# A change to a kernel

A Trainium2 kernel in raw Bass. Each change is traced through the code before it is run; then its result is given, and at the end why.

## The inputs

From the reference program:

~~~python
kernel_name = 'mk_gnn_preln_d4_gnn_r64_3d1b52'
~~~

The reference program's inputs, by name, type and shape:

~~~text
x: float32 [100000, 64]
src: int32 [50000]
dst: int32 [50000]
edge_attr_64: float32 [50000, 64]
L0_gnn_W3: float32 [128, 64]
L0_gnn_b3: float32 [128]
L0_gnn_W4: float32 [64, 128]
L0_gnn_b4: float32 [64]
L1_gnn_W: float32 [64, 64]
L1_gnn_b: float32 [64]
L1_gnn_eps: float32 []
L2_gnn_attn_w: float32 [1, 128]
L2_gnn_temp: float32 [9]
~~~

## The kernel

This version passes the check below. Parts that the changes do not touch are left out, as marked.

~~~python
_N, _E, _D = 100000, 50000, 64
def _build(nc, x, src, dst, edge_attr, W3, b3, W4, b4, W1, b1, eps, attn_w, temp, out):
    import math
    from contextlib import ExitStack
    import concourse.bass as bass
    from concourse import mybir
    f32, f16, i32 = mybir.dt.float32, mybir.dt.float16, mybir.dt.int32
    ALU = mybir.AluOpType
    ACT = mybir.ActivationFunctionType
    AXX = mybir.AxisListType.X
    ds = bass.ds
    P = 128
    N, E, D = _N, _E, _D
    HID = W3.shape[0]
    CH = 14
    NCH = 28
    COLS = CH * NCH
# ... lines 18 to 23 left out
    AW = D + 3
    REG = EP + 1
# ... lines 26 to 37 left out
    K3 = 10
# ... lines 39 to 41 left out
    with ctx:
        def sb(name, shape, dt=f32):
            return ctx.enter_context(nc.sbuf_tensor(name, shape, dt))
        def sem(name):
            return ctx.enter_context(nc.semaphore(name))
        def dram(name, shape, dt=f32):
            return nc.dram_tensor(name, shape, dt, kind="Internal").ap()
        KINDS = "abcde"
# ... lines 50 to 52 left out
        alt_d = dram("alt_d", [REG, AW])
# ... lines 54 to 71 left out
        idxC = sb("idxC", [P, COLS], i32)
# ... lines 73 to 80 left out
        after = sb("after", [P, COLS])
# ... lines 82 to 128 left out
        G = sb("G", [P, 2, CH, AW])
# ... lines 130 to 164 left out
        turns = sb("turns", [1, 2, 16], i32)
# ... lines 166 to 198 left out
        edge_slot = [spare[:, :, :], G[:, 1, :, 0:D]]
# ... lines 200 to 204 left out
        row_d = [rowsD, G[:, 0, :, :]]
# ... lines 206 to 244 left out
        widest_loaded = sem("widest_loaded")
        order_ready = sem("order_ready")
        x_gathered = [sem("x_gathered0"), sem("x_gathered1")]
# ... lines 248 to 254 stand in the diff
        own_loaded = [sem("own_loaded0"), sem("own_loaded1")]
        attr_gathered = [sem("attr_gathered0"), sem("attr_gathered1")]
# ... lines 257 to 302 left out
        dead_stored = sem("dead_stored")
        early_ready = sem("early_ready")
        early_stored = sem("early_stored")
        class Reached:
            def __init__(self, eng, name, start=0):
                self.eng, self.reg = eng, eng.alloc_register(name)
                eng.reg_mov(self.reg, start)
            def more(self, n):
                self.eng.reg_add(self.reg, self.reg, n)
                return self.reg
            def skip(self, n):
                self.eng.reg_add(self.reg, self.reg, n)
        FIRST = 1
        sp_waited, pool_waited, pe_waited = sem("sp_waited"), sem("pool_waited"), sem("pe_waited")
        def cols(t, c, n=CH):
            return t[:, ds(c * n, n)]
        def seats(table, first, c):
            return table[first:first + EP, :].rearrange("(p j) f -> p j f", p=P)[:, ds(c * CH, CH), :]
        def seat_rows(k, c):
            return seats(tab, SEAT0 + KINDS.index(k) % 2 * EP, c)
        def node_rows(k, first):
            rows = tab[ds(first * NK, NK * TILE), :].rearrange("(p j k) f -> p j k f", p=P, k=NK)
            return rows[:, :, KINDS.index(k), :]
        def nodes(table, first):
            return table[ds(first, TILE), :].rearrange("(p j) f -> p j f", p=P)
# ... lines 328 to 333 left out
        HALF_CH = CH // 2
        PIECES = [[(0, CH)], [(0, HALF_CH), (HALF_CH, CH)]]
        PARTS = [(0, 5), (5, 10), (10, CH)]
        SPLIT = NCH - K3
# ... lines 338 to 343 stand in the diff
        assert TAIL0 + sum(TAIL) == SPLIT
        staged = dram("staged", [P, DEAD, NK * D])
        whole = tab[0:NK * N, :].rearrange("(n k) f -> n (k f)", k=NK)
        WIDE = HALF_CH
        wide_rows = [wide_block[:, n * WIDE * NK * D:(n + 1) * WIDE * NK * D].rearrange("p (j f) -> p j f", j=WIDE)
                     for n in (0, 1)]
        def staged_rows(k, c):
            at = KINDS.index(k) * D
            return staged[:, ds(c * CH, CH), at:at + D]
# ... lines 353 to 357 left out
        def _(sp):
# ... lines 359 to 387 left out
            for t, z in ((even_d, ZERO), (alt_d, ZERO), (even_e, ZERO), (alt_e, ZERO)):
                sp.dma_start(t[z:z + 1, :], zrow[:, 0:t.shape[1]]).then_inc(zeros_stored, 16)
            def load_tiles(first, last):
                with sp.Fori(first, last) as i:
# ... lines 392 to 408 left out
            def store_edges(c, s):
                sp.wait_ge(edges_gathered[s], r_eg[s].more(16 * CH))
                sp.sem_inc(sp_waited, 1)
                sp.dma_start(seats(attr, 0, c), edge_slot[s]).then_inc(edges_stored[s], 16)
# ... lines 413 to 427 left out
            def load_staged(k, c, s):
# ... lines 429 to 431 left out
                sp.dma_start(G[:, s, :, 0:D], staged_rows(k, c)).then_inc(staged_loaded[s], 16)
            for n, k in enumerate("abc"):
# ... lines 434 to 448 left out
                def load_own(c, s, late=False):
# ... lines 450 to 453 left out
                    if k == "c" and not late:
                        sp.dma_start(ea[:, s, :, :], seats(attr, 0, c)).then_inc(ea_loaded[s], 16)
# ... lines 456 to 459 left out
                if k == "a":
                    for m in range(K3):
                        for h in (0, 1):
                            sp.wait_ge(staged_some[h], 16 * WIDE * (m + 1))
                            at = m * CH + h * WIDE
                            sp.dma_start(staged[:, at:at + WIDE, :], wide_rows[h]).then_inc(staged_stored[h], 16)
# ... lines 466 to 470 left out
                else:
                    sp.wait_ge(staged_ready, K3 + n)
# ... lines 473 to 479 left out
            sp.wait_ge(staged_ready, K3 + 3)
# ... lines 481 to 493 left out
            for n in range(K3):
                sp.wait_ge(dead_ready, n + 1)
                sp.dma_start(seats(alt_e, 0, SPLIT + (n - 1) % K3), dead_rows[(n - 1) % K3]).then_inc(dead_stored, 16)
        @block.gpsimd
        def _(pool):
# ... lines 499 to 511 left out
            def gather(to, table, index, s):
                pool.indirect_dma_start(to, None, table, bass.IndirectOffsetOnAxis(ap=index, axis=0),
                                        bounds_check=bound, oob_is_err=False).then_inc(s, 16)
# ... lines 515 to 604 left out
            def attr_rows(c):
# ... lines 606 to 611 left out
                for h in (0, 1):
                    at = c * CH + h * half
                    pool.wait_ge(attr_gathered[h], 16 * half * (c + 1))
                    pool.dma_start(attr.rearrange("(p j) f -> p j f", p=P)[:, at:at + half, :],
                                   G[:, 1, h * half:h * half + half, 0:D]).then_inc(attr_stored[h], 16)
# ... lines 617 to 621 left out
            for c in range(NCH):
                if c >= 2:
                    pool.wait_ge(x_gathered[c % 2], 16 * CH * (c // 2))
                for j in range(c * CH, c * CH + CH):
                    gather(X[:, j, :], x, dst_gat[:, j:j + 1], x_gathered[c % 2])
            gather(X[:, FC, :], x, fidx[:, F_DST:F_DST + 1], x_front)
# ... lines 628 to 635 left out
            def edge_rows(c, s):
                last_row(edge_attr)
                for j in range(CH):
                    gather(edge_slot[s][:, j, :], edge_attr, eidx[:, c * CH + j:c * CH + j + 1], edges_gathered[s])
# ... lines 640 to 646 left out
            def refill(k, c):
                pool.tensor_copy(idxs[:, 0, :], idxA[:, ds(c * CH + EARLY, CH)]).then_inc(pool_step, 1)
# ... lines 649 to 651 left out
                for j in range(CH):
                    gather(spare[:, j, :], tab, idxs[:, 0, j:j + 1], refilled)
# ... lines 654 to 658 left out
            def refill_all(k):
                many = pool.value_load(againI[0:1, 1:2], min_val=0, max_val=1)
                with pool.If(many > 0):
                    with pool.Fori(0, K3) as c:
# ... lines 663 to 665 left out
            def stage_rows():
                many = pool.value_load(againI[0:1, 1:2], min_val=0, max_val=1)
                for m in range(K3):
                    last_row(whole)
                    for h in (0, 1):
# ... lines 671 to 673 left out
                        for j in range(WIDE):
                            at = m * CH + h * WIDE + j
                            gather(wide_rows[h][:, j, :], whole, idxD[:, at:at + 1], staged_some[h])
                    with pool.If(many > 0):
# ... lines 678 to 683 left out
            def tail_rows(first, n):
                last_row(edge_attr)
                for c in range(first, first + n):
# ... lines 687 to 689 left out
                    for j in range(CH):
                        gather(ea[:, s, j, :], edge_attr, eidx[:, c * CH + j:c * CH + j + 1], tail_gathered)
                    pool.wait_ge(tail_gathered, 16 * CH * (sum(tails) + 1))
                    tails[s] += 1
                    pool.dma_start(seats(attr, 0, c), ea[:, s, :, :]).then_inc(tail_stored[s], 16)
            def sweep(k):
# ... lines 696 to 698 left out
                for c in range(SPLIT):
# ... lines 700 to 702 left out
                    r_used[s].skip(1)
                    pool.wait_ge(raw_stored[s], r_raw[s].reg)
# ... lines 705 to 711 stand in the diff
                    for c in range(SPLIT, NCH):
                        s = c % 2
# ... lines 714 to 716 left out
                        for j in range(CH):
                            gather(ea[:, s, j, :], edge_attr, eidx[:, c * CH + j:c * CH + j + 1], edges_late[s])
                for s in (0, 1):
                    if k != "c":
                        r_used[s].skip(K3 // 2)
                    r_raw[s].skip(16 * (K3 // 2))
# ... lines 723 to 743 stand in the diff
                    pool.sem_inc(pool_waited, 1)
                last_row(table)
                gather(tcar[:, 0:W], table, fidx[:, last:last + 1], f_gathered)
                gather(FR[:, 0, 0:W], table, fidx[:, at:at + 1], f_gathered)
            def front_rows(table, col, frm, wait=True):
                pool.wait_ge(f_ready, r_fr.more(1))
                pool.sem_inc(pool_waited, 1)
                last_row(table)
                scatter(table, fidx[:, col:col + 1], frm, f_stored)
# ... lines 753 to 781 left out
            def attention_end(to):
                front_sums(to, F_SEAT, F_TSEAT, AW)
                front_rows(to, F_SEAT_W, FR[:, 0, :], False)
# ... lines 785 to 787 left out
            attention_end(alt_d)
            with pool.Fori(1, K2 // 2) as n:
                for table, to, k in ((alt_d, even_d, 2 * n), (even_d, alt_d, 2 * n + 1)):
                    narrow_sweep(table, k, AW, gathered, gathered_rest)
                    attention_end(to)
            narrow_sweep(alt_d, K2, AW, gathered, gathered_rest)
# ... lines 794 to 799 left out
            r_es = Reached(pool, "pool_es", 16 * CH * K3)
# ... lines 801 to 807 left out
            def last_step(table, to, k):
                narrow_sweep(table, k, D, gathered3, gathered3_rest, WP)
                early_rows(0, CH - 4)
                pool.wait_ge(dead_stored, 16 * K3)
                pool.sem_inc(pool_waited, 1)
                front_sums(to, F_SEAT, F_TSEAT, D)
                early_rows(CH - 4, CH)
                front_rows(to, F_SEAT_W, FR[:, 0, 0:D], False)
# ... lines 816 to 818 left out
            with pool.Fori(1, K3 // 2) as n:
                last_step(alt_e, even_e, 2 * n)
                last_step(even_e, alt_e, 2 * n + 1)
            last_step(alt_e, even_e, K3)
# ... lines 823 to 828 left out
            with pool.Fori(1, K3 + 1) as k:
                again = pool.value_load(againI[0:1, ds(k, 1)], min_val=0, max_val=1)
                with pool.If(again > 0):
                    pool.tensor_copy(rowsA[:, :, :], X[:, ds(COLS - k * CH, CH), :])
                    pool.tensor_copy(idxs[:, 0, :], dst_out[:, ds(COLS - k * CH, CH)]).then_inc(pool_step, 1)
# ... lines 834 to 842 left out
        def _(act):
# ... lines 844 to 874 left out
            def store_rows(to, frm, s):
                act.wait_ge(rows_ready, r_rows.more(1))
                act.dma_start(to, frm).then_inc(s, 16)
            def store_raw(to, s, W):
                act.wait_ge(raw_ready, r_raw.more(1))
                act.dma_start(to, G[:, s, :, 0:W]).then_inc(raw_stored[s], 16)
# ... lines 881 to 918 left out
            def rows_b(s, first):
                conv_rows(s)
                act.dma_start(node_rows("b", first), row_be[s][:, :, :]).then_inc(dense_stored["b"][s], 16)
            def store_e(s, first):
                act.wait_ge(rows_ready, r_rows.more(1))
                act.dma_start(nodes(out, first), xout[:, s, :, :]).then_inc(out_stored[s], 16)
                act.dma_start(node_rows("e", first), row_be[s][:, :, :]).then_inc(dense_stored["e"][s], 16)
# ... lines 926 to 928 left out
            def dense_half(s, now, before, o, other):
# ... lines 930 to 941 left out
                rows_c(s, now)
# ... lines 943 to 973 left out
            def seat_pass(k, rows):
                r_to = [Reached(act, f"act_pass_{k}{s}", FIRST) for s in (0, 1)]
                def scaled_rows(c, s):
# ... lines 977 to 979 left out
                    part = X[:, ds(c * CH, CH), :]
# ... lines 981 to 997 left out
            def raw_and_hidden(c, s, before=None):
                store_raw(seats(raw, 0, c), s, D)
# ... lines 1000 to 1010 left out
            with act.Fori(0, NCH // 2) as i:
                for s in (0, 1):
                    store_raw(seats(raw, 0, 2 * i + s), s, D)
# ... lines 1014 to 1016 left out
            def raw_and_turn(c, s):
                store_raw(seats(raw, 0, c), s, D)
# ... lines 1019 to 1027 left out
                rows_of_d(2 * i + 1)
            raw_and_turn(NCH - 1, 1)
            rows_of_d(NCH - 2)
# ... lines 1031 to 1038 stand in the diff
                exps()
                if not last:
                    turn_copy(CH, TR_OF[1 - s])
                store_raw(seats(alt_d, 0, c), s, AW)
            def step_end():
                act.wait_ge(dif_ready, r_dif.more(1))
                nc.scalar.activation(ET[0:AW, :, :], DT[0:AW, :, :], ACT.Exp).then_inc(exp_ready, 1)
                act.wait_ge(dif_ready, r_dif.more(1))
# ... lines 1047 to 1060 stand in the diff
                    staged_chunk(2 * i + s, s)
            staged_chunk(NCH - 2, 0)
            staged_chunk(NCH - 1, 1, True)
            step_end()
            with act.Fori(1, K2 // 2) as n:
                step_d(even_d, 2 * n)
                step_d(alt_d, 2 * n + 1)
            step_d(even_d, K2)
# ... lines 1069 to 1078 stand in the diff
        @block.tensor
        def _(pe):
            r_rows = Reached(pe, "pe_rows")
# ... lines 1082 to 1112 left out
            def linear(rows, R, T=TR, w=w1T):
                turn(rows, R, T)
                for r in range(R):
                    h = r % 2
                    at = h * 512 + r // 2 * D
                    last = nc.tensor.matmul(T[:, at:at + D], hT[h * D:(h + 1) * D, r // 2, :],
                                            w[h * D:(h + 1) * D, :], start=True, stop=True)
                last.then_inc(conv_ready, 1)
            def turn_one(to, frm, n):
                pe.wait_ge(to_turn, r_turn.more(1))
                pe.sem_inc(pe_waited, 1)
                nc.tensor.transpose(to, frm, ident[0:n, 0:n]).then_inc(turned, 1)
# ... lines 1125 to 1130 left out
            for _ in range(2):
# ... lines 1132 to 1135 left out
            def count_nodes(j, first, last):
                pe.wait_ge(hot_ready, r_hot.more(1))
                pe.sem_inc(pe_waited, 1)
                for h in (0, 1):
                    end = nc.tensor.matmul(HI[0:NHI, h, :], hot_hi[:, j % NHOT, 0:NHI],
                                           hot_lo[:, j % NHOT, h * HALF:(h + 1) * HALF],
                                           start=first, stop=last)
# ... lines 1143 to 1171 left out
            def carry_turns(W):
                turn_one(MI[0:W, 0:P], tcar[:, 0:W], P)
                turn_one(MI[:, 128:128 + W], IT[0:W, :], W)
# ... lines 1175 to 1197 left out
            r_staged = [Reached(pe, f"pe_staged{s}", 16 * 3 * (K3 // 2)) for s in (0, 1)]
            with pe.Fori(0, K3 // 2):
# ... lines 1200 to 1214 left out
            with pe.Fori(0, K3):
                carry_turns(D)
        @block.vector
        def _(dve):
# ... lines 1219 to 1222 left out
            r_turned = Reached(dve, "dve_turned")
            r_stored = {k: Reached(dve, f"dve_st_{k}", FIRST) for k in "bcd"}
# ... lines 1225 to 1231 stand in the diff
            r_ea = [Reached(dve, f"dve_ea{s}") for s in (0, 1)]
            r_cl = Reached(dve, "dve_cl")
# ... lines 1234 to 1242 left out
            def fresh():
                dve.sem_clear(dve_step)
                steps[0] = 0
# ... lines 1246 to 1397 left out
            def norm(xr, to, R):
# ... lines 1399 to 1405 left out
                v.scalar_tensor_tensor(to, xm[:, 0:R, :], 0.0, wide(rs), ALU.max, ALU.mult).then_inc(dve_step, 1)
# ... lines 1407 to 1409 left out
            def dots(to, R, which=(0, 1)):
                for k in which:
# ... lines 1412 to 1414 left out
                    v.tensor_reduce(to[:, :, D + k:D + k + 1], xm[:, 0:R, :], AXX, ALU.add).then_inc(dve_step, 1)
                    dve.wait_ge(dve_step, nth())
            def attention_row(to, xr, R):
                dots(to, R, (1,))
                v.scalar_tensor_tensor(xr, to[:, :, 0:D], tempb[:, 0:1], xr, ALU.mult, ALU.add).then_inc(dve_step, 1)
                dve.wait_ge(dve_step, nth())
            def stage_a(to, xr, dv, R, ready):
                norm(xr, to, R)
                v.tensor_tensor(to, to, wide(dv), ALU.mult).then_inc(dve_step, 1)
# ... lines 1424 to 1483 left out
            def stage_e(to, xr, R, ready):
                norm(xr, to, R)
                v.scalar_tensor_tensor(xr, to, mixb[:, 0:1], xr, ALU.mult, ALU.add).then_inc(dve_step, 1)
# ... lines 1487 to 1616 left out
            def in_order(pay, to):
# ... lines 1618 to 1628 left out
                v.tensor_single_scalar(to, sorted_key.bitcast(i32), (1 << 18) - 1, op=ALU.bitwise_and).then_inc(dve_step, 1)
# ... lines 1630 to 1672 left out
            def at_one(to, where, arr):
                v.tensor_tensor(tmpA[:, :], where[:, :], arr, ALU.mult).then_inc(dve_step, 1)
                dve.wait_ge(dve_step, nth())
                v.tensor_reduce(to, tmpA[:, :], AXX, ALU.add).then_inc(dve_step, 1)
# ... lines 1677 to 1794 left out
            def rows_of_a(c, s, first=False):
                dve.wait_ge(x_gathered[s], r_x[s].more(16 * CH))
                v.tensor_copy(chn[:, 0, :], dinv[:, ds(c * CH, CH)])
                spread_of(xcols(c), CH)
                if not first:
                    dve.wait_ge(scaled, r_scaled.more(1))
                scales_of(c, s, chn[:, 0, :])
            fresh()
            for s in (0, 1):
                rows_of_a(s, s, True)
            with dve.Fori(1, NCH // 2) as i:
                fresh()
# ... lines 1807 to 1814 left out
            for k in range(1, K3 + 1):
                v.memset(again[:, k:k + 1], float(COLS - k * CH if k > 1 else EARLY))
            v.memset(again[:, K3 + 1:16], float(COLS))
            v.memset(turns[:, :, :], 0)
            v.tensor_scalar(full[:, 0:1], WB[:, 2:3], float(EARLY), None, ALU.is_gt)
            v.tensor_scalar(full[:, 1:2], WB[:, 2:3], float(EARLY), None, ALU.is_le)
            v.tensor_copy(WI[:, :], WB[0:1, :]).then_inc(dve_step, 1)
            dve.wait_ge(dve_step, nth())
# ... lines 1823 to 1829 stand in the diff
            v.tensor_scalar(WP[:, 1:2], full[0:1, 0:1], float(COLS - EARLY), float(EARLY), ALU.mult, ALU.add)
            v.tensor_copy(againI[:, :], again[0:1, :]).then_inc(dve_step, 1)
# ... lines 1832 to 1851 left out
            def sums(s, W, go, j0, j1):
                for j in range(j0, j1):
                    before = carry[:, 0:W] if j == j0 else G[:, s, j - 1, 0:W]
                    v.scalar_tensor_tensor(G[:, s, j, 0:W], before, go[:, j:j + 1], G[:, s, j, 0:W],
                                           ALU.mult, ALU.add).then_inc(dve_step, 1)
                    dve.wait_ge(dve_step, nth())
                v.tensor_copy(carry[:, 0:W], G[:, s, j1 - 1, 0:W]).then_inc(dve_step, 1)
                dve.wait_ge(dve_step, nth())
            def chain(s, W, go, j0=0, j1=CH):
                for j in range(j0, j1):
                    before = carry[:, 0:W] if j == 0 else G[:, s, j - 1, 0:W]
                    v.scalar_tensor_tensor(G[:, s, j, 0:W], before, go[:, j:j + 1], G[:, s, j, 0:W],
                                           ALU.mult, ALU.add).then_inc(dve_step, 1)
                    dve.wait_ge(dve_step, nth())
                if j1 == CH:
                    dve.sem_inc(raw_ready, 1)
                    v.tensor_copy(carry[:, 0:W], G[:, s, CH - 1, 0:W]).then_inc(dve_step, 1)
                    dve.wait_ge(dve_step, nth())
            def carry_in(W):
                dve.wait_ge(f_gathered, r_fg.more(32))
                to_pe()
                v.memset(TF[0:W, 0:1], 0.0)
                v.tensor_tensor_scan(TF[0:W, 1:P + 1], allcT[0:W, :], MI[0:W, 0:P], 0.0,
                                     ALU.mult, ALU.add).then_inc(dve_step, 1)
                dve.wait_ge(dve_step, nth())
                v.tensor_tensor(IT[0:W, :], TF[0:W, 0:P], c0T[0:W, :], ALU.mult).then_inc(dve_step, 1)
                dve.wait_ge(dve_step, nth())
                to_pe()
                v.tensor_tensor(FR[:, 0, 0:W], FR[:, 0, 0:W], MI[:, 128:128 + W], ALU.add).then_inc(dve_step, 1)
# ... lines 1881 to 1898 left out
            def rows_here(s, late):
                if late:
                    dve.wait_ge(staged_loaded[s], r_staged[s].more(16))
                else:
                    dve.wait_ge(gathered[s], r_gat[s].more(16 * CH))
            def sums_a(c, s, late):
                v.tensor_copy(chn[:, 2 * s, :], cols(cont, c))
                v.tensor_copy(chn[:, 2 * s + 1, :], dinv[:, ds(c * CH, CH)]).then_inc(dve_step, 1)
                dve.wait_ge(dve_step, nth())
                rows_here(s, late)
                chain(s, D, chn[:, 2 * s, :])
                dve.wait_ge(own_loaded[s], r_own[s].more(16))
                v.tensor_tensor(mixed[s][:, :, :], G[:, s, :, 0:D], own[:, s, :, :], ALU.add).then_inc(dve_step, 1)
# ... lines 1912 to 1951 left out
            def stage_c(m, o, dv, xr, R, ready, s=None):
# ... lines 1953 to 1956 left out
                parts = PARTS if R == CH else [(0, R)]
# ... lines 1958 to 1975 left out
            for first, last, late in ((0, SPLIT, False), (SPLIT, NCH, True)):
                with dve.Fori(first // 2, last // 2) as i:
                    fresh()
                    for s in (0, 1):
                        c = 2 * i + s
                        v.tensor_copy(chn[:, 0, :], cols(cont, c))
                        v.tensor_copy(chn[:, 1, :], dinv[:, ds(c * CH, CH)]).then_inc(dve_step, 1)
# ... lines 1983 to 1995 left out
            def sums_c(c, s, late):
                g = G[:, s, :, 0:D]
                v.tensor_copy(chn[:, s, :], cols(cont, c)).then_inc(dve_step, 1)
                dve.wait_ge(dve_step, nth())
                if late:
# ... lines 2001 to 2003 left out
                rows_here(s, late)
# ... lines 2005 to 2021 left out
            with dve.Fori(0, SPLIT // 2 - 1) as i:
                fresh()
# ... lines 2024 to 2027 left out
            sums_c(SPLIT - 1, 1, False)
            rows_of_d(SPLIT - 2, 0)
            sums_c(SPLIT, 0, True)
            rows_of_d(SPLIT - 1, 1)
            with dve.Fori(SPLIT // 2, NCH // 2 - 1) as i:
                fresh()
# ... lines 2034 to 2071 left out
            def next_seats():
                v.scalar_tensor_tensor(tmpA[:, :], colS[:, :], wcol[:, 0:1], szf[:, :], ALU.is_lt, ALU.mult).then_inc(dve_step, 1)
                dve.wait_ge(dve_step, nth())
                v.tensor_scalar(idxC[:, :], tmpA[:, :], offs[:, 0:1], None, ALU.add).then_inc(dve_step, 1)
                dve.wait_ge(dve_step, nth())
                dve.sem_inc(step_done, 1)
# ... lines 2078 to 2084 stand in the diff
                dve.wait_ge(dve_step, nth())
# ... lines 2086 to 2105 stand in the diff
                    r1, s1, e0, e1, a, p, rd, rw = (sm[:, k, j0:j1] for k in range(8))
                    p_all, a_all, rw_all = sm[:, 5, :], sm[:, 4, :], sm[:, 7, :]
                    if first:
                        if not late:
                            dots(g[:, j0:j1, :], n)
# ... lines 2111 to 2115 left out
                        v.memset(g[:, j0:j1, D + 2:D + 3], 1.0)
                        v.tensor_copy(s1, g[:, j0:j1, D]).then_inc(dve_step, 1)
                        dve.wait_ge(dve_step, nth())
                    else:
                        v.reciprocal(r1, g[:, j0:j1, D + 2]).then_inc(dve_step, 1)
                        dve.wait_ge(dve_step, nth())
                        v.tensor_tensor(s1, g[:, j0:j1, D], r1, ALU.mult).then_inc(dve_step, 1)
                        dve.wait_ge(dve_step, nth())
                    v.tensor_tensor(e0, s1, chn[:, 1, j0:j1], ALU.add).then_inc(dve_step, 1)
# ... lines 2125 to 2127 left out
                    v.tensor_tensor_scan(ms[:, 1:n + 1], chn[:, 2, j0:j1], e1, ms[:, 0:1],
# ... lines 2129 to 2136 left out
                    v.tensor_copy(mx[:, ds(c * CH + j0, n)], ms[:, 1:n + 1])
# ... lines 2138 to 2140 left out
                    v.tensor_tensor(a, expd[:, 0:n], chn[:, 0, j0:j1], ALU.mult)
                    if first:
# ... lines 2143 to 2146 left out
                    for a0, a1 in parts:
# ... lines 2148 to 2150 left out
                    chain(s, AW, a_all, j0, j1)
                    v.reciprocal(rd, g[:, j0:j1, D + 2]).then_inc(dve_step, 1)
                    dve.wait_ge(dve_step, nth())
                    v.tensor_tensor(s2V[:, ds(c * CH + j0, n)], g[:, j0:j1, D + 1], rd, ALU.mult)
                    v.tensor_scalar(rw, rd, wk[:, 0:1], None, ALU.mult).then_inc(dve_step, 1)
                    dve.wait_ge(dve_step, nth())
                    for a0, a1 in parts:
# ... lines 2158 to 2160 left out
                    if j1 == CH:
                        dve.sem_inc(used[s], 1)
                    for a0, a1 in parts:
                        part = X[:, ds(c * CH + a0, a1 - a0), :]
# ... lines 2165 to 2167 left out
                if first:
                    for start, stop, late in ((0, SPLIT, False), (SPLIT, NCH, True)):
                        with dve.Fori(start // 2, stop // 2) as i:
                            fresh()
                            for s in (0, 1):
                                attention_chunk(2 * i + s, s, late)
# ... lines 2174 to 2187 stand in the diff
                dve.wait_ge(dve_step, nth())
                at_one(fm[:, 3:4], tend, mx[:, :])
                v.tensor_copy(mrep[:, :], fm[:, 3:4].to_broadcast([P, AW])).then_inc(dve_step, 1)
# ... lines 2191 to 2251 left out
            fresh()
            step_d(1, True)
            begin()
            with dve.Fori(2, K2 + 1) as k:
                fresh()
# ... lines 2257 to 2267 left out
            fresh()
            for s in (0, 1):
                rows_of_e(s, s)
            with dve.Fori(1, NCH // 2) as i:
                fresh()
# ... lines 2273 to 2278 left out
            v.tensor_copy(idxC[:, :], idxA[:, :]).then_inc(dve_step, 1)
# ... lines 2280 to 2284 left out
            def early_copy(k):
                v.tensor_copy(ok[:, :], again[:, ds(k, 1)]).then_inc(dve_step, 1)
                dve.wait_ge(dve_step, nth())
                v.tensor_scalar(oidx[:, :], dst_out[:, ds(COLS - k * CH, CH)], ok[:, 0:1], None, ALU.add)
# ... lines 2289 to 2306 stand in the diff
                    dve.wait_ge(dve_step, nth())
                    sums(s, D, chn[:, 0, :], j0, j1)
                    for a0, a1 in parts:
                        end = v.tensor_tensor(g[:, a0:a1, :], g[:, a0:a1, :], wide(chn[:, 2, a0:a1]), ALU.mult)
                    end.then_inc(dve_step, 1)
                    dve.wait_ge(dve_step, nth())
                    if j1 == CH:
                        dve.sem_inc(raw_ready, 1)
                    for a0, a1 in parts:
                        part = X[:, ds(c * CH + a0, a1 - a0), :]
                        end = v.scalar_tensor_tensor(part, g[:, a0:a1, :], wk[:, 0:1], part, ALU.mult, ALU.add)
                    end.then_inc(dve_step, 1)
                    dve.wait_ge(dve_step, nth())
                dve.sem_inc(used[s], 1)
            late_sn, late_go, late_sum = mx, tmpB, mrep
            def dead_chunk(n):
                r = dead_rows[n]
                at = EARLY + n * CH
                for a0, a1 in PARTS:
                    end = v.tensor_tensor(r[:, a0:a1, :], r[:, a0:a1, :], wide(late_sn[:, at + a0:at + a1]), ALU.mult)
                end.then_inc(dve_step, 1)
                dve.wait_ge(dve_step, nth())
                for j in range(CH):
                    before = late_sum[:, 0:D] if j == 0 else r[:, j - 1, :]
                    v.scalar_tensor_tensor(r[:, j, :], before, cont[:, at + j:at + j + 1], r[:, j, :],
# ... lines 2332 to 2335 left out
                for a0, a1 in PARTS:
                    end = v.tensor_tensor(r[:, a0:a1, :], r[:, a0:a1, :], wide(dnorm[:, at + a0:at + a1]), ALU.mult)
                end.then_inc(dve_step, 1)
                dve.wait_ge(dve_step, nth())
            def carried(n):
                r = dead_rows[n]
                at = EARLY + n * CH
                t = TR_OF[n % 2][:, 0:CH * D].rearrange("p (j f) -> p j f", f=D)
                v.tensor_tensor(t, flat_rows(late_sum[:, 0:D], CH), wide(late_go[:, at:at + CH]), ALU.mult).then_inc(dve_step, 1)
# ... lines 2345 to 2348 left out
            def dead_out(n):
                at = EARLY + n * CH
                for a0, a1 in PARTS:
                    part = X[:, at + a0:at + a1, :]
# ... lines 2353 to 2355 left out
            def head():
# ... lines 2357 to 2363 left out
                dve.wait_ge(dead_gathered, 16 * K3)
                dead_chunk(0)
                for i in range(SPLIT // 2):
                    fresh()
                    last_chunk(2 * i, 0)
                    dead_chunk(i + 1)
                    last_chunk(2 * i + 1, 1)
# ... lines 2371 to 2376 left out
                carried(K3 - 1)
                dead_out(K3 - 1)
                early_copy(1)
                for n in range(K3 - 1):
                    carried(n)
            def step_e(k):
                v.tensor_copy(wcol[:, :], WB[:, ds(k, 1)])
# ... lines 2384 to 2398 stand in the diff
                dve.wait_ge(dve_step, nth())
                dve.sem_inc(f_ready, 1)
# ... lines 2401 to 2404 left out
                for n in range(K3 - 1):
# ... lines 2406 to 2411 left out
            with dve.Fori(1, K3 + 1) as k:
                fresh()
# ... lines 2414 to 2434 left out
~~~

## The check

Each version is built for the chip and then run in the instruction-level simulator with its race detector on. The run must end, and the outputs must be finite and agree with the reference within bounds. A version can fail by a data race, a semaphore race, a deadlock, NaN or inf, wrong values, a read of memory that it has not written, or a refusal by the build. The simulator fills memory that was never written with NaN and refuses most reads of bytes that still belong to an earlier tile. The race detector takes semaphore waits and drains, with what follows from them, as order. Queue order serves between TensorE's matmuls and transposes, except in the row-tile case below; on another engine it does not order a compute instruction's write after an earlier compute instruction's read, whatever the distance. It also counts as data races, when nothing orders them, two engines on one PSUM bank and 32-partition quadrant, reads included; two matmuls from different row tiles of one tiling mode into one bank and quadrant; and two Pool instructions in which different Q7 cores both read or both write the same 16 partitions, the cores being counted from each operand's start partition. A wait on an engine's compute instruction covers its earlier compute instructions. Most reads of SBUF or PSUM bytes last written under another tensor's name are refused, padding included.

## Change 1, to the kernel above

~~~diff
--- before.py
+++ after.py
@@ -248,7 +248,8 @@
         x_front = sem("x_front")
         gathered = [sem("gathered0"), sem("gathered1")]
         gathered3 = [sem("gathered3_0"), sem("gathered3_1")]
-        gathered_rest, gathered3_rest = sem("gathered_rest"), sem("gathered3_rest")
+        gathered_rest = [sem("gathered_rest0"), sem("gathered_rest1")]
+        gathered3_rest = [sem("gathered3_rest0"), sem("gathered3_rest1")]
         used = [sem("used0"), sem("used1")]
         raw_ready = sem("raw_ready")
         raw_stored = [sem("raw_stored0"), sem("raw_stored1")]
@@ -338,6 +339,9 @@
         EARLY = CH * SPLIT
         DEAD = CH * K3
         assert SPLIT % 2 == 0 and K3 % 2 == 0 and len(dead_rows) == K3
+        SINGLE, PAIRED, LARGE = 6, SPLIT, SPLIT + 4
+        TURNS = [(c, c + 1) for c in range(SINGLE)] + [(c, c + 2) for c in range(SINGLE, PAIRED, 2)]
+        TURNS += [(PAIRED, LARGE), (LARGE, NCH)]
         HEAD, MID, EDGES = 5, 8, 1
         TAIL = [8]
         TAIL0 = MID + 2 * EDGES
@@ -705,7 +709,7 @@
                     pool.sem_inc(pool_waited, 1)
                     r_raw[s].skip(16)
                     for j in range(CH):
-                        to = gathered_rest if k == "d" and s == 1 and j >= HALF_CH else gathered[s]
+                        to = gathered_rest[s] if k == "d" and j >= HALF_CH else gathered[s]
                         gather(G[:, s, j, 0:D], tab, idxA[:, c * CH + j:c * CH + j + 1], to)
                 if k == "c":
                     last_row(edge_attr)
@@ -723,21 +727,22 @@
             def narrow_sweep(table, k, W, done, rest, widths=WI):
                 wide_to = pool.value_load(widths[0:1, ds(k, 1)], min_val=0, max_val=COLS)
                 last_row(table)
-                for i in range(NCH // 2):
-                    with pool.If(wide_to > i * (2 * CH)):
-                        for s in (0, 1):
+                for first, stop in TURNS:
+                    with pool.If(wide_to > first * CH):
+                        for c in range(first, stop):
+                            s = c % 2
                             pool.wait_ge(used[s], r_used[s].reg)
                             pool.sem_inc(pool_waited, 1)
                             r_used[s].skip(1)
                             pool.wait_ge(raw_stored[s], r_raw[s].reg)
                             pool.sem_inc(pool_waited, 1)
                             r_raw[s].skip(16)
-                            if i == 0 and s == 0:
+                            if c == 0:
                                 pool.wait_ge(f_stored, r_fs.reg)
                                 pool.sem_inc(pool_waited, 1)
                             for j in range(CH):
-                                at = (2 * i + s) * CH + j
-                                gather(G[:, s, j, 0:W], table, idxC[:, at:at + 1], rest if s == 1 and j >= HALF_CH else done[s])
+                                at = c * CH + j
+                                gather(G[:, s, j, 0:W], table, idxC[:, at:at + 1], rest[s] if j >= HALF_CH else done[s])
             def front_sums(table, at, last, W):
                 for s in (0, 1):
                     pool.wait_ge(raw_stored[s], r_raw[s].reg)
@@ -1031,8 +1036,8 @@
             rows_of_d(NCH - 1)
             turn_copy(2)
             root(2)
-            def raw_chunk(table, c, s):
-                for _ in PIECES[s]:
+            def raw_chunk(table, c, s, pieces):
+                for _ in pieces:
                     exps()
                 store_raw(seats(table, 0, c), s, AW)
             def staged_chunk(c, s, last=False):
@@ -1047,14 +1052,31 @@
                 nc.scalar.activation(fm[:, 6:8], fm[:, 4:6], ACT.Exp).then_inc(exp_ready, 1)
             def step_d(table, k):
                 wide_to = act.value_load(WI[0:1, ds(k, 1)], min_val=0, max_val=COLS)
-                with act.Fori(0, NCH // 2) as i:
-                    with act.If(i * (2 * CH) < wide_to):
+                act.reg_mov(at_chunk, 0)
+                for first, stop in ((LARGE, NCH), (PAIRED, LARGE)):
+                    with act.If(wide_to > first * CH):
+                        now = act.snap(at_chunk, min_val=0, max_val=NCH - (stop - first))
+                        for m in range(stop - first):
+                            raw_chunk(table, now + m, m % 2, PIECES[0])
+                        act.reg_add(at_chunk, at_chunk, stop - first)
+                with act.Fori(0, (PAIRED - SINGLE) // 2) as i:
+                    with act.If(i * (2 * CH) + wide_to > (PAIRED - 2) * CH):
+                        now = act.snap(at_chunk, min_val=0, max_val=NCH - 2)
                         for s in (0, 1):
-                            raw_chunk(table, 2 * i + s, s)
+                            raw_chunk(table, now + s, s, PIECES[0])
+                        act.reg_add(at_chunk, at_chunk, 2)
+                with act.Fori(0, SINGLE // 2) as i:
+                    with act.If(i * (2 * CH) + wide_to > (SINGLE - 2) * CH):
+                        now = act.snap(at_chunk, min_val=0, max_val=NCH - 2)
+                        raw_chunk(table, now, 0, PIECES[1])
+                        with act.If(now * CH + CH < wide_to):
+                            raw_chunk(table, now + 1, 1, PIECES[1])
+                        act.reg_add(at_chunk, at_chunk, 2)
                 step_end()
+            at_chunk = act.alloc_register("act_chunk")
             with act.Fori(0, SPLIT // 2) as i:
                 for s in (0, 1):
-                    raw_chunk(alt_d, 2 * i + s, s)
+                    raw_chunk(alt_d, 2 * i + s, s, PIECES[s])
             turn_copy(CH, TR_OF[0])
             with act.Fori(SPLIT // 2, NCH // 2 - 1) as i:
                 for s in (0, 1):
@@ -1069,10 +1091,19 @@
             seat_pass("e", row_be)
             def step_e(table, first, k):
                 wide_to = act.value_load(WP[0:1, ds(k, 1)], min_val=0, max_val=COLS)
-                with act.Fori(0, NCH // 2) as i:
+                with act.Fori(0, SINGLE // 2) as i:
+                    with act.If(i * (2 * CH) < wide_to):
+                        store_raw(seats(table, first, 2 * i), 0, D)
+                        with act.If(i * (2 * CH) + CH < wide_to):
+                            store_raw(seats(table, first, 2 * i + 1), 1, D)
+                with act.Fori(SINGLE // 2, PAIRED // 2) as i:
                     with act.If(i * (2 * CH) < wide_to):
                         for s in (0, 1):
                             store_raw(seats(table, first, 2 * i + s), s, D)
+                for a, b in ((PAIRED, LARGE), (LARGE, NCH)):
+                    with act.If(wide_to > a * CH):
+                        for c in range(a, b):
+                            store_raw(seats(table, first, c), c % 2, D)
             with act.Fori(0, K3 // 2) as n:
                 step_e(alt_e, 0, 2 * n + 1)
                 step_e(even_e, 0, 2 * n + 2)
@@ -1225,7 +1256,8 @@
             r_seats = {k: [Reached(dve, f"dve_seats_{k}{s}", FIRST) for s in (0, 1)] for k in "ae"}
             r_gat = [Reached(dve, f"dve_gat{s}") for s in (0, 1)]
             r_gat3 = [Reached(dve, f"dve_gat3_{s}") for s in (0, 1)]
-            r_rest, r_rest3 = Reached(dve, "dve_rest"), Reached(dve, "dve_rest3")
+            r_rest = [Reached(dve, f"dve_rest{s}") for s in (0, 1)]
+            r_rest3 = [Reached(dve, f"dve_rest3_{s}") for s in (0, 1)]
             r_staged = [Reached(dve, f"dve_staged{s}") for s in (0, 1)]
             r_own = [Reached(dve, f"dve_own{s}") for s in (0, 1)]
             r_late = [Reached(dve, f"dve_late{s}") for s in (0, 1)]
@@ -1823,7 +1855,7 @@
             v.tensor_copy(WP[:, :], WI[:, :])
             v.tensor_copy(turns[:, 0, 2:16], WB[0:1, 2:16])
             v.tensor_scalar(turns[:, 0, 1:2], full[0:1, 0:1], float(COLS - EARLY), None, ALU.mult)
-            v.memset(turns[:, 1, 1:2], SPLIT // 2)
+            v.memset(turns[:, 1, 1:2], SPLIT)
             v.tensor_tensor(again[:, 2:16], WB[:, 2:16], again[:, 2:16], ALU.is_gt)
             v.tensor_tensor(again[:, 1:2], WB[:, 2:3], again[:, 1:2], ALU.is_gt).then_inc(dve_step, 1)
             dve.wait_ge(dve_step, nth())
@@ -2078,7 +2110,8 @@
             spread()
             dve.wait_ge(f_stored, r_fs.more(16))
             dve.sem_inc(step_done, 1)
-            at_pair = dve.alloc_register("dve_pair")
+            at_chunk = dve.alloc_register("dve_chunk")
+            worked = dve.alloc_register("dve_worked")
             def step_d(k, first=False):
                 v.tensor_copy(wcol[:, :], WB[:, ds(k, 1)])
                 v.tensor_copy(wk[:, :], tempb[:, ds(k, 1)]).then_inc(dve_step, 1)
@@ -2086,20 +2119,20 @@
                 v.memset(ms[:, 0:1], NEG).then_inc(dve_step, 1)
                 dve.wait_ge(dve_step, nth())
                 begin()
-                def attention_chunk(c, s, late=False):
+                def attention_chunk(c, s, late=False, pieces=None):
                     g = G[:, s, :, :]
                     v.tensor_copy(chn[:, 0, :], cols(cont, c))
                     v.tensor_copy(chn[:, 1, :], cols(s2E, c))
                     v.tensor_copy(chn[:, 2, :], cols(pen, c)).then_inc(dve_step, 1)
                     dve.wait_ge(dve_step, nth())
-                    for j0, j1 in PIECES[0] if late else PIECES[s]:
+                    for j0, j1 in PIECES[0] if late else pieces or PIECES[s]:
                         if late:
                             dve.wait_ge(staged_loaded[s], r_staged[s].more(32))
-                        elif j0 == 0:
-                            dve.wait_ge(gathered[s], r_gat[s].more(16 * j1))
-                        else:
-                            dve.wait_ge(gathered_rest, r_rest.more(16 * (j1 - j0)))
-                        attention_piece(c, s, j0, j1, PARTS if s == 0 or late else [(j0, j1)], late)
+                        if not late and j0 == 0:
+                            dve.wait_ge(gathered[s], r_gat[s].more(16 * HALF_CH))
+                        if not late and j1 == CH:
+                            dve.wait_ge(gathered_rest[s], r_rest[s].more(16 * (CH - HALF_CH)))
+                        attention_piece(c, s, j0, j1, PARTS if j1 - j0 == CH else [(j0, j1)], late)
                 def attention_piece(c, s, j0, j1, parts, late):
                     n = j1 - j0
                     g = G[:, s, :, :]
@@ -2174,14 +2207,31 @@
                     next_table(-EP)
                 else:
                     wide_to = dve.value_load(WI[0:1, ds(k, 1)], min_val=0, max_val=COLS)
-                    dve.reg_mov(at_pair, 0)
-                    with dve.Fori(0, NCH // 2) as i:
-                        with dve.If(i * (2 * CH) + wide_to > COLS - 2 * CH):
+                    dve.reg_mov(at_chunk, 0)
+                    for a, b in ((LARGE, NCH), (PAIRED, LARGE)):
+                        with dve.If(wide_to > a * CH):
+                            now = dve.snap(at_chunk, min_val=0, max_val=NCH - (b - a))
+                            for m in range(b - a):
+                                if m % 2 == 0:
+                                    fresh()
+                                attention_chunk(now + m, m % 2, pieces=PIECES[0])
+                            dve.reg_add(at_chunk, at_chunk, b - a)
+                    with dve.Fori(0, (PAIRED - SINGLE) // 2) as i:
+                        with dve.If(i * (2 * CH) + wide_to > (PAIRED - 2) * CH):
                             fresh()
-                            pair_now = dve.snap(at_pair, min_val=0, max_val=NCH // 2 - 1)
+                            now = dve.snap(at_chunk, min_val=0, max_val=NCH - 2)
                             for s in (0, 1):
-                                attention_chunk(pair_now * 2 + s, s)
-                            dve.reg_add(at_pair, at_pair, 1)
+                                attention_chunk(now + s, s, pieces=PIECES[0])
+                            dve.reg_add(at_chunk, at_chunk, 2)
+                    with dve.Fori(0, SINGLE // 2) as i:
+                        with dve.If(i * (2 * CH) + wide_to > (SINGLE - 2) * CH):
+                            fresh()
+                            now = dve.snap(at_chunk, min_val=0, max_val=NCH - 2)
+                            attention_chunk(now, 0, pieces=PIECES[1])
+                            with dve.If(now * CH + CH < wide_to):
+                                fresh()
+                                attention_chunk(now + 1, 1, pieces=PIECES[1])
+                            dve.reg_add(at_chunk, at_chunk, 2)
                 fresh()
                 v.memset(MF[0:AW, 0:1], NEG)
                 v.tensor_scalar(IT[0:AW, :], allcT[0:AW, :], -NEG, NEG, ALU.mult, ALU.add).then_inc(dve_step, 1)
@@ -2289,18 +2339,18 @@
                 v.tensor_copy(rowsA[:, :, :], X[:, ds(COLS - k * CH, CH), :]).then_inc(dve_step, 1)
                 dve.wait_ge(dve_step, nth())
                 dve.sem_inc(early_ready, 1)
-            def last_chunk(c, s):
+            def last_chunk(c, s, pieces=None):
                 g = G[:, s, :, 0:D]
                 v.tensor_copy(chn[:, 0, :], cols(cont, c))
                 v.tensor_copy(chn[:, 2, :], dnorm[:, ds(c * CH, CH)])
                 v.tensor_copy(chn[:, 1, :], cols(snE, c)).then_inc(dve_step, 1)
                 dve.wait_ge(dve_step, nth())
-                for j0, j1 in PIECES[s]:
-                    parts = PARTS if s == 0 else [(j0, j1)]
+                for j0, j1 in pieces or PIECES[s]:
+                    parts = PARTS if j1 - j0 == CH else [(j0, j1)]
                     if j0 == 0:
-                        dve.wait_ge(gathered3[s], r_gat3[s].more(16 * j1))
-                    else:
-                        dve.wait_ge(gathered3_rest, r_rest3.more(16 * (j1 - j0)))
+                        dve.wait_ge(gathered3[s], r_gat3[s].more(16 * HALF_CH))
+                    if j1 == CH:
+                        dve.wait_ge(gathered3_rest[s], r_rest3[s].more(16 * (CH - HALF_CH)))
                     for a0, a1 in parts:
                         end = v.tensor_tensor(g[:, a0:a1, :], g[:, a0:a1, :], wide(chn[:, 1, a0:a1]), ALU.mult)
                     end.then_inc(dve_step, 1)
@@ -2384,15 +2434,39 @@
                 v.tensor_copy(wk[:, :], mixb[:, ds(k, 1)]).then_inc(dve_step, 1)
                 dve.wait_ge(dve_step, nth())
                 todo = dve.value_load(turns[0:1, 0, ds(k, 1)], min_val=0, max_val=COLS)
-                dve.reg_mov(at_pair, dve.value_load(turns[0:1, 1, ds(k, 1)], min_val=0, max_val=NCH // 2 - 1))
-                with dve.Fori(0, NCH // 2) as i:
-                    with dve.If(i * (2 * CH) + todo > COLS - 2 * CH):
+                dve.reg_mov(at_chunk, dve.value_load(turns[0:1, 1, ds(k, 1)], min_val=0, max_val=NCH - 2))
+                dve.reg_mov(worked, 0)
+                for a, b in ((LARGE, NCH), (PAIRED, LARGE)):
+                    with dve.If(todo > a * CH):
+                        dve.wait_ge(dead_stored, 16 * K3)
+                        now = dve.snap(at_chunk, min_val=0, max_val=NCH - (b - a))
+                        for m in range(b - a):
+                            if m % 2 == 0:
+                                fresh()
+                            last_chunk(now + m, m % 2, PIECES[0])
+                        dve.reg_add(at_chunk, at_chunk, b - a)
+                        dve.reg_add(worked, worked, b - a)
+                with dve.Fori(0, (PAIRED - SINGLE) // 2) as i:
+                    with dve.If(i * (2 * CH) + todo > (PAIRED - 2) * CH):
                         fresh()
                         dve.wait_ge(dead_stored, 16 * K3)
-                        pair_now = dve.snap(at_pair, min_val=0, max_val=NCH // 2 - 1)
+                        now = dve.snap(at_chunk, min_val=0, max_val=NCH - 2)
                         for s in (0, 1):
-                            last_chunk(pair_now * 2 + s, s)
-                        dve.reg_add(at_pair, at_pair, 1)
+                            last_chunk(now + s, s, PIECES[0])
+                        dve.reg_add(at_chunk, at_chunk, 2)
+                        dve.reg_add(worked, worked, 2)
+                with dve.Fori(0, SINGLE // 2) as i:
+                    with dve.If(i * (2 * CH) + todo > (SINGLE - 2) * CH):
+                        fresh()
+                        dve.wait_ge(dead_stored, 16 * K3)
+                        now = dve.snap(at_chunk, min_val=0, max_val=NCH - 2)
+                        last_chunk(now, 0, PIECES[1])
+                        so_far = dve.snap(worked, min_val=0, max_val=NCH - 2)
+                        with dve.If(so_far * CH + CH < todo):
+                            fresh()
+                            last_chunk(now + 1, 1, PIECES[1])
+                        dve.reg_add(at_chunk, at_chunk, 2)
+                        dve.reg_add(worked, worked, 2)
                 fresh()
                 carry_in(D)
                 v.tensor_scalar(FR[:, 0, 0:D], FR[:, 0, 0:D], dnorm[:, FC:FC + 1], None, ALU.mult).then_inc(dve_step, 1)
~~~

### Trace

1. Hunks in order.
   - Semaphores: `gathered_rest` and `gathered3_rest` become lists per slot s.
   - Constants: SPLIT = 28 - 10 = 18, so SINGLE, PAIRED, LARGE = 6, 18, 22. TURNS is six singles, six pairs from 6 to 16, then (18,22) and (22,28).
   - Pool `sweep("d")`: columns 7..13 of both slots go to `gathered_rest[s]`.
   - Pool `narrow_sweep`: one If per entry of TURNS, with c%2 as slot into G, from `idxC`.
   - ACT `raw_chunk` takes pieces; `step_d` walks large blocks, pairs, singles with register `at_chunk`; `step_e` walks singles, pairs, large.
   - DVE: `r_rest`, `r_rest3` lists; `turns[:, 1, 1:2]` becomes 18; `attention_chunk`, `last_chunk` take pieces and wait on both halves; the loops of `step_d` and `step_e` are rebuilt with `at_chunk`, in `step_e` with `worked` too.

2. Do the half-gather counts agree? For kind d or a narrow chunk, Pool sends 7 gathers to `done[s]` and 7 to `rest[s]`, 112 each. DVE waits `r_gat[s].more(16 * HALF_CH)` at j0 == 0 and `r_rest[s].more(16 * (CH - HALF_CH))` at j1 == CH. For (0,14) both waits come before the piece; for (0,7),(7,14) one each. Kinds a to c still put 224 on `gathered[s]` and `rows_here` waits 224. The late staged chunks use `staged_loaded` only. Each wait takes the full amount issued so far, and Pool may not refill slot s until `used[s]`. The counts balance per chunk.

3. Do the exponentials balance? First step: DVE takes PIECES[s] and ACT `raw_chunk(alt_d, 2 * i + s, s, PIECES[s])`; the late chunks take one piece. In later steps both engines use PIECES[0] in large blocks and pairs and PIECES[1] in singles, in the same order. Balanced while both run the same number of chunks.

4. Does `fresh()` inside an If upset the step counts? Each trip of the pair and single loops starts with `fresh()`, the large block does so at even m, and another `fresh()` follows the loops. A skipped inner If leaves the counter to be cleared before the next use. No wait depends on a count from a skipped branch.

5. `step_e(1)` start. `WP[1]` is 252 unless `full`, so Pool runs chunks 0..17 (252 > 252 is false for the large entry), ACT runs 18 stores, and DVE's `head` works 18. `todo` = 0: the single loop's best trip is 56 + 0 > 56, false. With `full`, todo = 140: pairs pass at 140 > 84 and 140 > 112, 4 chunks; then so_far = 4, 6, 8 and 126 < 140, 6 more: 10, filling 28. `at_chunk` starts at 18 and max_val 26 admits it. Agreement on both paths.

6. Number of chunks per narrow step, Pool against DVE, small width: wide_to = 49. Pool tests 0, 14, 28, 42: chunks 0..3. DVE: no pair (thresholds 84..224). Singles: trip 0, 49 > 56 false; trip 1, 77 > 56, now = 0, both chunks (14 < 49); trip 2, 105 > 56, now = 2, 42 < 49, both. Four each. With 40, now = 2 and 42 < 40 is false: three on both. Equal.

7. Larger width, 100. Pool: singles 0..5, pair (6,8) as 100 > 84: 8 chunks. DVE pairs: the trip with threshold 84 passes, giving chunks 0, 1 and at_chunk = 2. Singles: now = 2 (42 < 100), now = 4 (70 < 100), now = 6 (98 < 100): 8 chunks. Equal.

8. Width 90: does the rounding still match? Pool: 90 > 84, so `for c in range(first, stop)` gathers 6 and 7 without another test: 8 chunks. DVE: pair gives 0, 1; singles at now = 2, 4 give 2..5; now = 6 runs chunk 6, then `dve.If(now * CH + CH < wide_to)` is 98 < 90, false. DVE runs 7. ACT's `act.If(now * CH + CH < wide_to)` is also false: 7 stores. Pool's counts moved on 8. The singles sit at the end of DVE's walk, where `now` is past the pairs, yet the test still asks whether that chunk is narrower than the width; Pool has rounded up to a pair there.

9. General condition: any width whose ceil(wide/14) is odd and in 7..17 mismatches. In (252,308] Pool does 22, and DVE's last single needs 294 < wide; above 308 it needs 378 < wide. The same test with `so_far` stands in `step_e`, where ACT's forward walk runs the pair in full, so ACT too exceeds DVE.

10. Consequence at 90 in `step_d`. Pool's `r_raw[1]` has skipped 16 for chunk 7. `attention_end` calls `front_sums`, whose `pool.wait_ge(raw_stored[s], r_raw[s].reg)` for s = 1 wants a store that ACT never issues. DVE then enters `carry_in`-like work that waits for front gathers Pool has not issued. Nothing else raises `raw_stored[1]`: a hang.

11. Do the drawn widths meet the condition? The lines that form `WB` are left out. With 50000 edges over 100000 nodes, in-degree averages 0.5; if the live seats of step k are those of destination groups still fed by a deeper edge, widths fall roughly by half each step, about 196, 97, 48, 24 columns. Those are estimates for random edges. 97 gives ceil 7, odd, the failing case; 196 lies at the boundary of 14 and 15. Chunk counts of at least 7 occur in about two steps, and either being odd is enough.

12. Other places. ACT `step_e` thresholds match Pool entry by entry. Slots stay c%2 because `now` is always even in DVE and ACT. The `now` bounds: large max 22, pairs and singles 26, reached at most by 26. Two semaphores and a few registers are added; the totals are left out.

13. Weighing. Synchronization per chunk is sound. The one fault found is the tail test in the single loops, comparing the position with the unrounded width after Pool has rounded to pairs or blocks. It bites for an odd count above six, which the estimated widths make likely though not certain. The expected failure is a hang on `raw_stored[1]` in an attention step, or the same count mismatch later in `step_e`; with all counts even or small the version would pass.

Verdict before the run: it deadlocks (chance of passing: 36 in 100).

### Result

The version deadlocked.

~~~text
DeadlockException: Deadlock detected!
simulate(): machine quiescent with 6 timeline(s) still parked — deadlock:
  Core 0: ACT waits for DVE, DVE waits for PL, PL waits for ACT.
  The program has branches, so an instruction said to be still to come may never run.
  Core 0: ACT is stuck at I-11818 (Activation, kernel.py:1052): dif_ready (Sem193) is 62 and must be >= 63. DVE I-21550 (EventSemaphore, just before kernel.py:2170) adds 1 on each pass of its loop, and DVE is stuck in that loop at I-23325; 17 more instructions would add to it.
  Core 0: DVE is stuck at I-23325 (EventSemaphore, just before kernel.py:2264): f_gathered (Sem204) is 128 and must be >= 160. PL I-6073 (DMACopy, kernel.py:517) would add 16, but comes 2 instructions after I-6071, where PL is stuck; 13 more instructions would add to it.
  Core 0: PL is stuck at I-6071 (EventSemaphore, just before kernel.py:517): raw_stored1 (Sem152) is 1025 and must be >= 1041. ACT I-11592 (DMACopy, kernel.py:885) adds 16 on each pass of its loop, and ACT is stuck in that loop at I-11818; 34 more instructions would add to it.
  Core 0: PE is stuck at I-13672 (EventSemaphore, just before kernel.py:1155): to_turn (Sem202) is 21 and must be >= 22. DVE I-23298 (EventSemaphore, just before kernel.py:2243) adds 1 on each pass of its loop, and DVE is stuck in that loop at I-23325; 7 more instructions would add to it.
  ... the rest is left out
~~~

## Trying a fix

Step 8 found this fault and step 10 its hang: PL's `raw_stored1` stands at 1025 and needs 1041, one 16-count store that ACT skipped. DVE's `f_gathered` and ACT's `dif_ready` waits follow. The tail test needs a count of singles alone, in `step_e` too, as step 9 says.

~~~diff
--- before.py
+++ after.py
@@ -1054,4 +1054,5 @@
                 wide_to = act.value_load(WI[0:1, ds(k, 1)], min_val=0, max_val=COLS)
                 act.reg_mov(at_chunk, 0)
+                act.reg_mov(singles, 0)
                 for first, stop in ((LARGE, NCH), (PAIRED, LARGE)):
                     with act.If(wide_to > first * CH):
@@ -1070,9 +1071,12 @@
                         now = act.snap(at_chunk, min_val=0, max_val=NCH - 2)
                         raw_chunk(table, now, 0, PIECES[1])
-                        with act.If(now * CH + CH < wide_to):
+                        so_far = act.snap(singles, min_val=0, max_val=SINGLE - 2)
+                        with act.If(so_far * CH + CH < wide_to):
                             raw_chunk(table, now + 1, 1, PIECES[1])
                         act.reg_add(at_chunk, at_chunk, 2)
+                        act.reg_add(singles, singles, 2)
                 step_end()
             at_chunk = act.alloc_register("act_chunk")
+            singles = act.alloc_register("act_singles")
             with act.Fori(0, SPLIT // 2) as i:
                 for s in (0, 1):
@@ -2209,4 +2213,5 @@
                     wide_to = dve.value_load(WI[0:1, ds(k, 1)], min_val=0, max_val=COLS)
                     dve.reg_mov(at_chunk, 0)
+                    dve.reg_mov(worked, 0)
                     for a, b in ((LARGE, NCH), (PAIRED, LARGE)):
                         with dve.If(wide_to > a * CH):
@@ -2229,8 +2234,10 @@
                             now = dve.snap(at_chunk, min_val=0, max_val=NCH - 2)
                             attention_chunk(now, 0, pieces=PIECES[1])
-                            with dve.If(now * CH + CH < wide_to):
+                            so_far = dve.snap(worked, min_val=0, max_val=SINGLE - 2)
+                            with dve.If(so_far * CH + CH < wide_to):
                                 fresh()
                                 attention_chunk(now + 1, 1, pieces=PIECES[1])
                             dve.reg_add(at_chunk, at_chunk, 2)
+                            dve.reg_add(worked, worked, 2)
                 fresh()
                 v.memset(MF[0:AW, 0:1], NEG)
@@ -2446,5 +2453,4 @@
                             last_chunk(now + m, m % 2, PIECES[0])
                         dve.reg_add(at_chunk, at_chunk, b - a)
-                        dve.reg_add(worked, worked, b - a)
                 with dve.Fori(0, (PAIRED - SINGLE) // 2) as i:
                     with dve.If(i * (2 * CH) + todo > (PAIRED - 2) * CH):
@@ -2455,5 +2461,4 @@
                             last_chunk(now + s, s, PIECES[0])
                         dve.reg_add(at_chunk, at_chunk, 2)
-                        dve.reg_add(worked, worked, 2)
                 with dve.Fori(0, SINGLE // 2) as i:
                     with dve.If(i * (2 * CH) + todo > (SINGLE - 2) * CH):
@@ -2462,5 +2467,5 @@
                         now = dve.snap(at_chunk, min_val=0, max_val=NCH - 2)
                         last_chunk(now, 0, PIECES[1])
-                        so_far = dve.snap(worked, min_val=0, max_val=NCH - 2)
+                        so_far = dve.snap(worked, min_val=0, max_val=SINGLE - 2)
                         with dve.If(so_far * CH + CH < todo):
                             fresh()
~~~

Above 84 columns all three trips pass with counts 0, 2, 4, and 70 is below the width, so six singles always run. Up to 84 the count equals `now`, as before. The totals match `TURNS`: 8 at width 90, 22 up to 308, then 28; the full first step keeps its ten. One ACT register is new. A race or wrong value that the hang hid is the remaining risk; a pass is more likely. Chance of passing: 83 in 100.

The patched version passed the check.

The run confirms that with these hunks the drawn widths finish with right values and no race; the version was not run on a chip. It cures the fault, adds no wait, and keeps the regrouping. It gives up no overlap. It costs one ACT register with its updates, and updates of `worked` in DVE's `step_d`; `step_e` loses two such updates. The `step_e` hunks were never run alone, so the need for them rests on the code's arithmetic. No further place to mend shows in the printed lines.

## Why change 1 failed

The case turns on the kernel's own rule that a wait needs its increments: Pool, ACT and DVE must take the same number of chunks in each step, whatever order each walks them in. Before the change every engine took whole pairs. Pool tested `wide_to > i * (2 * CH)`, ACT the same condition, and DVE a threshold that passed equally often, so nothing trimmed a tail. A chip would hang too; the Trainium skill's page on debugging hangs lists unsatisfiable semaphore waits as a cause.

The trace in hindsight. The verdict before the run was right. Step 8 decided it, and step 10 named the wait, `raw_stored[1]`.

Step 13 is false where it says "with all counts even or small the version would pass". Width 270 is 20 chunks, even; Pool runs 22, and the last single fails 294 < 270, so 21 run. Width 330 (24 chunks) fails as well. Step 9's own thresholds, 294 and 378, already say so.

Step 12 gives the large blocks one bound of 22. That is `NCH - (b - a)` for the block from 22 to 28; for the block from 18 to 22 it is 24. The `now` there is 0 or 6, so the slip has no effect.

Step 11 guessed the widths, since the lines forming `WB` are left out. The result settles that some width mismatches, by one slot-1 chunk, in an attention step. The failing run stopped before it could show step 9's same fault in `step_e`; the patched version removes it there too.

To carry over. When a loop is regrouped into blocks on several engines that walk the groups in different orders, count the chunks per engine for widths that end inside each kind of group; a trimming test must leave the same chunk count on every engine. Here a count of the singles alone does that, because it does not include chunks from groups that every engine has rounded up.
